# A change to a kernel

A Trainium2 kernel in raw Bass. Each change is traced through the code before it is run; then its result is given, and at the end why.

## The inputs

From the reference program:

~~~python
kernel_name = 'mk_xattn_ffn_d2_seqx_r8_28faa9'
~~~

The reference program's inputs, by name, type and shape:

~~~text
x: float32 [4, 512, 128]
ctx_1024: float32 [4, 77, 128]
mask_BxSxS2_ik0: int32 [4, 512, 77]
L0_xattn_fm_w: float32 [8, 8]
L0_xattn_fm_b: float32 [8]
L0_xattn_fc_w: float32 [128, 256]
L0_xattn_fc_b: float32 [128]
L0_ffn_gate_W: float32 [128, 8]
L0_ffn_W1: float32 [8, 128, 64]
L0_ffn_b1: float32 [8, 64]
L0_ffn_W2: float32 [8, 64, 128]
L0_ffn_b2: float32 [8, 128]
L0_ffn_Ws1: float32 [128, 64]
L0_ffn_bs1: float32 [64]
L0_ffn_Ws2: float32 [64, 128]
L0_ffn_bs2: float32 [128]
L0_ffn_route_scale: float32 []
L1_xattn_Wq: float32 [128, 128]
L1_xattn_bq: float32 [128]
L1_xattn_Wk: float32 [128, 128]
L1_xattn_bk: float32 [128]
L1_xattn_Wv: float32 [128, 128]
L1_xattn_bv: float32 [128]
L1_xattn_Wo: float32 [128, 128]
L1_xattn_bo: float32 [128]
L1_ffn_gate_w: float32 [8, 128]
L1_ffn_gate_up_w: float32 [8, 1024, 128]
L1_ffn_down_w: float32 [8, 128, 512]
~~~

## The kernel

This version passes the check below. Parts that the changes do not touch are left out, as marked.

~~~python
from contextlib import ExitStack
import concourse.bass as bass
from concourse import mybir
F32 = mybir.dt.float32
F32R = mybir.dt.float32r
BF16 = mybir.dt.bfloat16
I32 = mybir.dt.int32
ALU = mybir.AluOpType
ACT = mybir.ActivationFunctionType
AX = mybir.AxisListType
P = 128
NB, SEQ, D = 4, 512, 128
NI = SEQ // P
KEYS = 77
HEADS, HD, FD = 16, 8, 16
HH = HEADS // 2
HK = HH * KEYS
NC = -(-HK // P)
E0, H0 = 8, 64
E1, F1 = 8, 512
WR = 3
NT = NB * NI
CH = 2
ROWS = NT * P
NBLK = CH * NT + E1 - 1
EPS = 1e-5
BIG = 3.0e38
SCALE = float(D) ** -0.5
NJ = 2 * NC
LAG = 2
RING = 5
STEPS = NB * NJ + LAG
UNITS = 2 * NI
UNIT = HH * (FD + 1)
AV_BANKS = (3, 6, 7)
UNIT_GROUPS = ((0, 3), (3, 4), (4, 6), (6, 8))
EARLY = 2
HOT_DVE = 27
VAL_DVE = 8
XR = 4
UNROLL = 8
PACK = 6
LOOP0 = 4
LOOP1 = LOOP0 + (NBLK - 1 - LOOP0) // UNROLL * UNROLL
def max_banks(b, j):
    return 6 if b == 0 and j % 2 else 4
def chunks_of_step(m):
    c = m - LAG
    if not 0 < c < NB * NJ or c % NJ == 0:
        return []
    return [c - 1, c] if c % NJ == 1 else [c]
def chunk_rows(c):
    return min(P, HK - c * P)
def chunk_heads(c):
    first = c * P // KEYS
    last = (c * P + chunk_rows(c) - 1) // KEYS
    return first, last + 1
def two_layer_kernel(nc, A, out):
    with ExitStack() as ctx:
        def sem(name):
            return ctx.enter_context(nc.semaphore(name))
        def sb(name, shape, dt=F32, at=ctx):
            return at.enter_context(nc.sbuf_tensor(name, shape, dt))
        ps = ctx.enter_context(nc.psum_tensor("ps", [P, 8, 512], F32))
        bank = [ps[:, i, :] for i in range(8)]
# ... lines 66 to 111 left out
        KT = sb("KT", [P, NB * KEYS], at=l0)
        VT = sb("VT", [P, NB * KEYS], at=l0)
# ... lines 114 to 141 left out
        on = sb("on", [P, NI, HEADS * FD], at=l0)
        onT = sb("onT", [P, NI, 2, P], at=l0)
        l0.close()
        mlp = ExitStack()
        hraw = sb("hraw", [P, 2, SEQ], at=mlp)
        hg = sb("hg", [P, 2, 4, SEQ], at=mlp)
        hs = sb("hs", [H0, 2, SEQ], at=mlp)
        gT3 = sb("gT3", [3 * E0, NB, SEQ], BF16, at=mlp)
        mlp.close()
        r_hot = sb("r_hot", [P, CH * NT, P], BF16)
        b_val = sb("b_val", [P, CH * NT, 2, NBLK], BF16)
        slots = ExitStack()
        b_hot = sb("b_hot", [P, CH * NT, NBLK], BF16, at=slots)
        slots.close()
        gl = sb("gl", [P, 2, F1])
        hh = sb("hh", [P, 2, F1])
        hhT = sb("hhT", [P, 2, 4, P])
        xg = sb("xg", [P, XR, D])
        xghi = sb("xghi", [P, 2, P], F32R)
        xglo = sb("xglo", [P, 2, P], F32R)
        yb = sb("yb", [P, 2, D])
        sc = sb("sc", [P, 2, NI, KEYS])
        scm = sb("scm", [P, 2, NI])
        pr = sb("pr", [P, NB, NI, KEYS])
        prT = sb("prT", [KEYS, 2, SEQ])
        srec = sb("srec", [P, 2, NI])
        upn = sb("upn", [P, WR, 2 * F1])
        uphi = sb("uphi", [P, E1 * 2 * F1], F32R)
        uplo = sb("uplo", [P, E1 * 2 * F1], F32R)
        dnT = sb("dnT", [P, E1 * F1])
        onehot = sb("onehot", [P, CH, NT, E1])
        wgt = sb("wgt", [P, CH, NT])
        cnt = sb("cnt", [P, NT + 1, E1], BF16)
        lower = sb("lower", [P, P], BF16)
        onesb = sb("onesb", [P, P], BF16)
        before = sb("before", [P, E1, E1])
        iota_n = sb("iota_n", [P, E1, NT])
        iota_k = sb("iota_k", [P, NBLK])
        iota_r = sb("iota_r", [P, P], BF16)
        tile_q = sb("tile_q", [P, CH * NT], BF16)
        p_one = sb("p_one", [P, 1])
# ... lines 183 to 194 left out
        m_k = sc[0:1, :, :, :].rearrange("p s i k -> p (s i k)")[:, 0:NBLK * E1].rearrange("p (k e) -> p k e", e=E1)
        m_kf = sb("m_kf", [1, NBLK])
        blk_e = sb("blk_e", [1, NBLK], I32)
        m_pack = sb("m_pack", [1, NBLK])
        blk_es = sb("blk_es", [1, NBLK + PACK], I32)
        inv = sb("inv", [P, 2, NBLK])
        row_f = sb("row_f", [P, 3, NBLK])
        src_row = sb("src_row", [P, NBLK], I32)
        dst_row = sb("dst_row", [P, NBLK], I32)
        yc = dnT[:, :].rearrange("p (b c i d) -> p b c i d", b=NB, c=CH, i=NI)
        xn_dram = nc.dram_tensor("xn_dram", (ROWS, D), F32, kind="Internal").ap()
        y_dram = nc.dram_tensor("y_dram", (CH * ROWS + NBLK * P, D), F32, kind="Internal").ap()
        XT2 = (0, 1, 7, 1)
        XT3 = (5, 5, 5, 1)
        def load_sem(name):
            return sem("ld_" + name)
        ld_x = [load_sem(f"x{b}") for b in range(NB)]
        ld_ctx, ld_fm, ld_w, ld_small, ld_mask = (load_sem(n) for n in ("ctx", "fm", "w", "small", "mask"))
        ld_up = [load_sem(f"up{e}") for e in range(E1)]
        ld_dn = [load_sem(f"dn{e}") for e in range(E1)]
        stored = sem("stored")
        pool_ident, pool_const, pool_mask, pool_ind, pool_kb = (sem("pool_" + n) for n in ("ident", "const", "mask", "ind", "kb"))
        pool_kbf = sem("pool_kbf")
        pool_xb, pool_rstd = sem("pool_xb"), sem("pool_rstd")
        dve_c, dve_link = sem("dve_c"), sem("dve_link")
        pe_ctxT, pe_fm, pe_kz, pe_kv, pe_ak, pe_vt = (sem("pe_" + n) for n in ("ctxT", "fm", "kz", "kv", "ak", "vt"))
        dve_ctxT, dve_fmT, dve_Wz, dve_kf, dve_kb = (sem("dve_" + n) for n in ("ctxT", "fmT", "Wz", "kf", "kb"))
        act_kv, act_ak = (sem("act_" + n) for n in ("kv", "ak"))
        act_kf, act_vx = sem("act_kf"), sem("act_vx")
        dve_mv, dve_xn, pe_xT, xT_ready = sem("dve_mv"), sem("dve_xn"), sem("pe_xT"), sem("act_xT")
        dve_route = sem("dve_route")
        pe_z, act_qhi, act_q, dve_q = sem("pe_z"), sem("act_qhi"), sem("act_q"), sem("dve_q")
        pe_max, dve_max, dve_nm, pe_nmT, act_nmT = (sem(n) for n in ("pe_max", "dve_max", "dve_nm", "pe_nmT", "act_nmT"))
        pe_sc, act_ex, pe_av, dve_on, pe_onT, act_onT, pe_fc = (
            sem(n) for n in ("pe_sc", "act_ex", "pe_av", "dve_on", "pe_onT", "act_onT", "pe_fc"))
        dve_x = sem("dve_x")
        pe_lg, act_lg, dve_g, pe_gT, dve_gT, pe_G, pe_h, act_h, dve_hg, pe_y = (
            sem(n) for n in ("pe_lg", "act_lg", "dve_g", "pe_gT", "dve_gT", "pe_G", "pe_h", "act_h", "dve_hg", "pe_y"))
        pe_s1, dve_s1, act_s1, pe_pT, act_pT, pe_o1 = (sem(n) for n in ("pe_s1", "dve_s1", "act_s1", "pe_pT", "act_pT", "pe_o1"))
        act_uphi, dve_uplo = sem("act_uphi"), sem("dve_uplo")
        dve_cnt, pe_rank, dve_hot, pe_inv, dve_idx = (sem(n) for n in ("dve_cnt", "pe_rank", "dve_hot", "pe_inv", "dve_idx"))
        pe_xg, dve_xg, pe_up, act_gl, dve_h, pe_hT, act_hT, pe_y1, dve_y1 = (
            sem(n) for n in ("pe_xg", "dve_xg", "pe_up", "act_gl", "dve_h", "pe_hT", "act_hT", "pe_y1", "dve_y1"))
        dve_posf, dve_bhot, dve_rhot, pool_rhot = (sem(n) for n in ("dve_posf", "dve_bhot", "dve_rhot", "pool_rhot"))
        dve_bval, act_bval, pool_bval = (sem(n) for n in ("dve_bval", "act_bval", "pool_bval"))
        xn_stored = sem("xn_stored")
        gathered = [sem(f"gathered{r}") for r in range(XR)]
        scattered = [sem("scattered0"), sem("scattered1")]
        y_loaded = [sem(f"y_loaded{b}") for b in range(NB)]
        act_y, dve_y, dve_out, pool_out = sem("act_y"), sem("dve_y"), sem("dve_out"), sem("pool_out")
        x_dram = A["x"].rearrange("b (i p) d -> b p i d", p=P)
        out_dram = out.rearrange("b (i p) d -> b p i d", p=P)
        mask_dram = A["mask_BxSxS2_ik0"].rearrange("b (i p) k -> b p i k", p=P)
        def row(name):
            return A[name].rearrange("(a n) -> a n", a=1)
        def col(name):
            return A[name].rearrange("(n a) -> n a", a=1)
        def everywhere(name, n=P):
            return A[name].partition_broadcast(n)
        block = ctx.enter_context(nc.Block())
        N_SMALL = 14
        N_FM = 2
        N_W = 9
        @block.sync
        def _(sp):
            sp.dma_start(ctx_tok[:, :, :], A["ctx_1024"].rearrange("b k d -> k b d")).then_inc(ld_ctx, 16)
            sp.dma_start(fm[:, 0:HD], A["L0_xattn_fm_w"]).then_inc(ld_fm, 16)
            sp.dma_start(fm[:, HD:HD + 1], col("L0_xattn_fm_b")).then_inc(ld_fm, 16)
# ... lines 263 to 278 left out
            sp.dma_start(b1[:, :], A["L0_ffn_b1"].rearrange("(c a) h -> (a h) c", a=2),
                         allow_slow_non_contiguous=True).then_inc(ld_small, 16)
            sp.dma_start(bs1[:, :], col("L0_ffn_bs1")).then_inc(ld_small, 16)
            for t in range(3):
                sp.dma_start(b2[E0 * t:E0 * t + E0, :], A["L0_ffn_b2"]).then_inc(ld_small, 16)
            sp.dma_start(route_scale[:, :], A["L0_ffn_route_scale"].partition_broadcast(P)).then_inc(ld_small, 16)
            for b in range(NB):
                sp.dma_start(mask_i[:, b, :].rearrange("p (i k) -> p i k", i=NI), mask_dram[b]).then_inc(ld_mask, 16)
            sp.wait_ge(pe_fc, NB)
            sp.wait_ge(dve_on, len(UNIT_GROUPS) * NB)
            sp.wait_ge(act_onT, NB * NI)
            sp.wait_ge(pool_mask, 3)
            for e in range(E1):
                if e >= WR:
                    sp.wait_ge(dve_uplo, 2 * (e - WR + 1))
                sp.dma_start(upn[:, e % WR, :], A["L1_ffn_gate_up_w"][:, e, :]).then_inc(ld_up[e], 16)
                sp.dma_start(dnT[:, e * F1:(e + 1) * F1], A["L1_ffn_down_w"][:, e, :]).then_inc(ld_dn[e], 16)
            for b in range(NB):
                sp.wait_ge(dve_xn, (3 * NB + b + 1) * NI)
                sp.dma_start(xn_dram[b * SEQ:(b + 1) * SEQ, :].rearrange("(i p) d -> p i d", p=P), xn[:, b, :, :]).then_inc(xn_stored, 16)
            for s in range(2):
                sp.wait_ge(scattered[s], 16 * ((NBLK - s + 1) // 2))
            for b in range(NB):
                for c in range(CH):
                    sp.dma_start(yc[:, b, c, :, :],
                                 y_dram[c * ROWS + b * SEQ:c * ROWS + (b + 1) * SEQ, :].rearrange("(i p) d -> p i d", p=P))\
                        .then_inc(y_loaded[b], 16)
            for b in range(NB):
                if b < NB - 1:
                    sp.wait_ge(pool_out, b + 1)
                else:
                    sp.wait_ge(dve_out, 1)
                sp.dma_start(out_dram[b], x[:, b, :, :]).then_inc(stored, 16)
            sp.wait_ge(stored, 16 * NB)
        def wide(ap, *shape):
            return ap.to_broadcast(list(shape))
        @block.gpsimd
        def _(g):
            link = [0]
            def ordered(ins):
                link[0] += 1
                ins.then_inc(pool_const, 1)
                g.wait_ge(pool_const, link[0])
            def band(t, pattern, mult, width, base=0):
                ordered(g.affine_select(out=t, in_=t, compare_op=ALU.is_ge, fill=0.0, base=base,
                                        pattern=pattern, channel_multiplier=mult))
                ordered(g.affine_select(out=t, in_=t, compare_op=ALU.is_ge, fill=0.0, base=width - 1 - base,
                                        pattern=[[-s, n] for s, n in pattern], channel_multiplier=-mult))
            def layernorm_rstd(k):
                for b in range(NB):
                    g.wait_ge(dve_mv, k * NB + b + 1)
                    ordered(g.tensor_scalar(rstd[:, b, :], mv[:, b, :, 1], EPS, None, ALU.add))
                    g.tensor_tensor(rstd[:, b, :], rstd[:, b, :], neghalf[:, :], ALU.pow).then_inc(pool_rstd, 1)
            def add_bias(k):
                for b in range(NB):
                    if k == 0:
                        g.wait_ge(ld_x[b], 16)
                        g.wait_ge(ld_small, 16 * N_SMALL)
                    else:
                        g.wait_ge(dve_x, (k - 1) * NB + b + 1)
                    g.tensor_tensor(xb[:, b, :, :], x[:, b, :, :], wide(biases[:, k:k + 1, :], P, NI, D), ALU.add)\
                        .then_inc(pool_xb, 1)
# ... lines 341 to 348 left out
            band(isgn[:, :, 0, :], [[0, HH], [-1, HD]], 1, 1)
            g.tensor_scalar(isgn[:, :, 1, :], isgn[:, :, 0, :], -1.0, None, ALU.mult).then_inc(pool_mask, 1)
            g.tensor_scalar(mask16[:, 1, :], mask16[:, 0, :], -1.0, None, ALU.mult).then_inc(pool_mask, 1)
            ordered(g.memset(neghalf[:, :], -0.5))
            layernorm_rstd(0)
# ... lines 354 to 374 left out
            ordered(g.iota(iota8[:, :, :], pattern=[[0, NT], [-1, E0]], base=E0, channel_multiplier=0,
                           allow_small_or_imprecise_dtypes=True))
            for part in range(3):
                ordered(g.memset(selGt[:, part, :], 1.0))
# ... lines 379 to 399 left out
            layernorm_rstd(3)
            def const(t, value=None, **iota):
                if value is not None:
                    ordered(g.memset(t, value))
                else:
                    ordered(g.iota(t, allow_small_or_imprecise_dtypes=True, **iota))
            const(lower[:, :], 1.0)
            ordered(g.affine_select(out=lower[:, :], in_=lower[:, :], compare_op=ALU.is_gt, fill=0.0, base=0,
                                    pattern=[[1, P]], channel_multiplier=-1))
            const(onesb[:, :], 1.0)
            const(cnt[:, NT, :], 0.0)
            const(before[:, :, :], 1.0)
            ordered(g.affine_select(out=before[:, :, :], in_=before[:, :, :], compare_op=ALU.is_gt, fill=0.0, base=0,
                                    pattern=[[1, E1], [-1, E1]], channel_multiplier=0))
            const(iota_n[:, :, :], pattern=[[0, E1], [P, NT]], base=0, channel_multiplier=0)
            const(iota_k[:, :], pattern=[[1, NBLK]], base=0, channel_multiplier=0)
            const(iota_r[:, :], pattern=[[1, P]], base=0, channel_multiplier=0)
            const(tile_q[:, :], pattern=[[1, CH * NT]], base=0, channel_multiplier=0)
            const(p_one[:, :], pattern=[[0, 1]], base=1, channel_multiplier=1)
            g.iota(pad_row[:, :], pattern=[[P, NBLK]], base=CH * ROWS + 1, channel_multiplier=1,
                   allow_small_or_imprecise_dtypes=True).then_inc(pool_mask, 1)
            def gather(k):
                if k >= XR:
                    g.wait_ge(pe_xg, k - XR + 1)
                g.indirect_dma_start(xg[:, k % XR, :], None, xn_dram,
                                     bass.IndirectOffsetOnAxis(ap=src_row[:, k:k + 1], axis=0)).then_inc(gathered[k % XR], 16)
            def scatter(k):
                g.wait_ge(dve_y1, k + 1)
                g.indirect_dma_start(y_dram, bass.IndirectOffsetOnAxis(ap=dst_row[:, k:k + 1], axis=0),
                                     yb[:, k % 2, :], None).then_inc(scattered[k % 2], 16)
            g.wait_ge(dve_posf, 1)
            for n in range(HOT_DVE, CH * NT):
                if n == HOT_DVE + 2:
                    g.wait_ge(dve_bhot, 1)
                    g.tensor_tensor(b_val[:, VAL_DVE:, 0, :], b_hot[:, VAL_DVE:, :],
                                    wide(tile_q[:, VAL_DVE:].unsqueeze(2), P, CH * NT - VAL_DVE, NBLK), ALU.mult).then_inc(pool_bval, 1)
                g.tensor_scalar(r_hot[:, n, :], iota_r[:, :], m_posf[:, 0, n:n + 1], None, ALU.is_equal).then_inc(pool_rhot, 1)
            g.wait_ge(dve_idx, 1)
            g.wait_ge(xn_stored, 16 * NB)
            for k in range(NBLK):
                gather(k)
                if k >= XR + 2:
                    scatter(k - XR - 2)
            for k in range(NBLK - XR - 2, NBLK):
                scatter(k)
            for b in range(NB - 1):
                g.wait_ge(dve_y, (b + 1) * NI)
                g.wait_ge(act_y, (b + 1) * NI)
                g.tensor_tensor(x[:, b, :, :], x[:, b, :, :], yc[:, b, 1, :, :], ALU.add).then_inc(pool_out, 1)
        @block.vector
        def _(v):
            link = [0]
            routed = [0]
            def step(ins):
                if routed[0]:
                    routed[0] += 1
                    ins.then_inc(dve_route, 1)
                else:
                    link[0] += 1
                    ins.then_inc(dve_link, 1)
            def settle():
                if routed[0] > 1:
                    v.wait_ge(dve_route, routed[0] - 1)
                else:
                    v.wait_ge(dve_link, link[0])
            def layernorm_stats(b):
                for i in range(NI):
                    step(v.bn_stats(stats[:, b, i, :], x[:, b, i, :]))
                settle()
                for i in range(NI):
                    ins = v.bn_aggr(mv[:, b, i, :], stats[:, b, i, :])
                    if i < NI - 1:
                        step(ins)
                settle()
                ins.then_inc(dve_mv, 1)
            def layernorm_apply(k, b):
                v.wait_ge(pool_rstd, k * NB + b + 1)
                for i in range(NI):
                    v.tensor_scalar(xn[:, b, i, :], x[:, b, i, :], mv[:, b, i, 0:1], rstd[:, b, i:i + 1],
                                    ALU.subtract, ALU.mult).then_inc(dve_xn, 1)
            def first_best(t0, t1, src, best, onehot_):
                t, n = slice(t0, t1), t1 - t0
                def w(i):
                    return wide(r_m[:, i, t].unsqueeze(2), P, n, E0)
# ... lines 484 to 493 left out
            def second_best(t0, t1):
                t = slice(t0, t1)
                step(v.scalar_tensor_tensor(out=r_a[:, t, :], in0=r_o1[:, t, :], scalar=-BIG, in1=r_s[:, t, :],
                                            op0=ALU.mult, op1=ALU.add))
                settle()
                first_best(t0, t1, r_a, 2, r_o2)
            def best_weights(t0, t1):
                m, t = r_m, slice(t0, t1)
                step(v.tensor_tensor(m[:, 4, t], m[:, 0, t], m[:, 2, t], ALU.add))
                settle()
                step(v.reciprocal(m[:, 5, t], m[:, 4, t]))
                settle()
                step(v.tensor_tensor(m[:, 0, t], m[:, 0, t], m[:, 5, t], ALU.mult))
                step(v.tensor_tensor(m[:, 2, t], m[:, 2, t], m[:, 5, t], ALU.mult))
                settle()
# ... lines 509 to 546 left out
            def max_of(b, j):
                i, half = divmod(j, 2)
                pair = max_banks(b, j)
                v.wait_ge(pe_max, b * 2 * NI + j + 1)
                v.tensor_reduce(mx[:, b % 2, i, half * HH:half * HH + HH].rearrange("p (a h) -> p a h", a=2),
                                ps[:, pair:pair + 2, 0:HK // 2].rearrange("p a (h k) -> p a h k", h=HH // 2),
                                AX.X, ALU.max).then_inc(dve_max, 1)
            def negate_max(b):
# ... lines 555 to 557 left out
                m, r = mx[:, b % 2], nmr[:, b % 2]
                step(v.tensor_scalar(nm[:, b % 2, :, 0, :], m, -1.0, None, ALU.mult))
                settle()
                step(v.scalar_tensor_tensor(out=r, in0=m, scalar=-1.0, in1=nm[:, b % 2, :, 0, :], op0=ALU.mult, op1=ALU.subtract))
# ... lines 562 to 578 left out
            def gate_scores(part, t0, t1):
                t = slice(t0, t1)
                v.wait_ge(act_lg, part + 1)
                step(v.tensor_scalar(r_s[:, t, :], r_s[:, t, :], 1.0, None, ALU.add))
                settle()
                step(v.reciprocal(r_s[:, t, :], r_s[:, t, :]))
                settle()
                step(v.tensor_scalar(r_s[:, t, :], r_s[:, t, :], route_scale[:, 0:1], None, ALU.mult))
                settle()
            def gate_parts(t0, t1):
                t, n = slice(t0, t1), t1 - t0
                step(v.tensor_tensor(r_o1[:, t, :], r_o1[:, t, :], wide(r_m[:, 0, t].unsqueeze(2), P, n, E0), ALU.mult))
                step(v.tensor_tensor(r_o2[:, t, :], r_o2[:, t, :], wide(r_m[:, 2, t].unsqueeze(2), P, n, E0), ALU.mult))
# ... lines 592 to 601 left out
            def attention_out(b):
                v.wait_ge(pe_fc, b + 1)
                v.wait_ge(pool_xb, b + 1)
                v.tensor_tensor(x[:, b, :, :].rearrange("p i d -> p (i d)"), bank[0],
                                xb[:, b, :, :].rearrange("p i d -> p (i d)"), ALU.add).then_inc(dve_x, 1)
                v.wait_ge(dve_x, b + 1)
                layernorm_stats(b)
# ... lines 609 to 636 left out
            def copy_gates(b):
                v.wait_ge(pe_gT, b + 1)
                v.tensor_copy(gT3[:, b, :], bank[7].bitcast(BF16)[0:3 * E0, 0:SEQ]).then_inc(dve_gT, 1)
# ... lines 640 to 683 left out
            def low_weights(e):
                for c in range(2):
                    n = 2 * e + c
                    cols = slice(n * SEQ, (n + 1) * SEQ)
                    v.wait_ge(act_uphi, n + 1)
                    v.tensor_tensor(uplo[:, cols], upn[:, e % WR, c * SEQ:(c + 1) * SEQ], uphi[:, cols].bitcast(F32),
                                    ALU.subtract).then_inc(dve_uplo, 1)
# ... lines 691 to 758 left out
            settle()
            step(v.tensor_scalar(m_posi[:, 1, :], m_posi[:, 0, :], P - 1, None, ALU.bitwise_and))
            step(v.tensor_scalar(m_posi[:, 2, :], m_posi[:, 0, :], 7, None, ALU.logical_shift_right))
            settle()
            v.tensor_copy(m_posf[:, :, :], m_posi[:, 1:3, :]).then_inc(dve_posf, 1)
# ... lines 764 to 769 left out
            for n in range(HOT_DVE):
                v.tensor_scalar(r_hot[:, n, :], iota_r[:, :], m_posf[:, 0, n:n + 1], None, ALU.is_equal).then_inc(dve_rhot, 1)
            v.wait_ge(pe_inv, 1)
            step(v.tensor_copy(inv[:, :, :], bank[7][:, 0:2 * NBLK].rearrange("p (a k) -> p a k", a=2)))
            settle()
            q, u, row, t0, t1 = inv[:, 0, :], inv[:, 1, :], row_f[:, 0, :], row_f[:, 1, :], row_f[:, 2, :]
            step(v.scalar_tensor_tensor(out=row, in0=q, scalar=float(P), in1=u, op0=ALU.mult, op1=ALU.add))
            step(v.tensor_scalar(t0, q, float(NT), -float(ROWS), ALU.is_ge, ALU.mult))
            step(v.scalar_tensor_tensor(out=t1, in0=u, scalar=0.0, in1=pad_row[:, :], op0=ALU.is_equal, op1=ALU.mult))
            settle()
            step(v.scalar_tensor_tensor(out=t0, in0=row, scalar=-1.0, in1=t0, op0=ALU.add, op1=ALU.add))
            step(v.scalar_tensor_tensor(out=t1, in0=row, scalar=-1.0, in1=t1, op0=ALU.add, op1=ALU.add))
            settle()
            step(v.tensor_scalar(src_row[:, :], t0, 0.0, None, ALU.max))
            settle()
            v.tensor_copy(dst_row[:, :], t1).then_inc(dve_idx, 1)
            step(v.tensor_tensor(m_k[:, :, :], wide(m_ce[0:1, :].unsqueeze(1), 1, NBLK, E1),
                                 wide(iota_k[0:1, :].unsqueeze(2), 1, NBLK, E1), ALU.is_le))
            settle()
            step(v.tensor_reduce(m_kf[:, :], m_k[:, :, :], AX.X, ALU.add))
            settle()
            step(v.tensor_scalar(m_kf[:, :], m_kf[:, :], float(E1 - 1), None, ALU.min))
            settle()
            step(v.tensor_copy(blk_e[:, :], m_kf[:, :]))
            end = NBLK - PACK + 3
            body = slice(LOOP0, end)
            step(v.tensor_copy(m_pack[:, body], m_kf[:, LOOP0 - 2:end - 2]))
            for j in range(1, PACK):
                settle()
                step(v.scalar_tensor_tensor(out=m_pack[:, body], in0=m_kf[:, LOOP0 - 2 + j:end - 2 + j],
                                            scalar=float(E1 ** j), in1=m_pack[:, body], op0=ALU.mult, op1=ALU.add))
            settle()
            v.tensor_copy(blk_es[:, body], m_pack[:, body]).then_inc(dve_hot, 1)
            def split_xg(k, s):
                v.wait_ge(pe_xg, k + 1)
                v.tensor_copy(xghi[:, s, :], bank[7][:, 0:P]).then_inc(dve_xg, 1)
                v.wait_ge(dve_xg, 2 * k + 1)
                v.tensor_tensor(xglo[:, s, :], bank[7][:, 0:P], xghi[:, s, :].bitcast(F32), ALU.subtract).then_inc(dve_xg, 1)
            def gate_up(k, s, first=False):
                v.wait_ge(act_gl, k + 1)
                if not first:
                    v.wait_ge(pe_hT, k - 1)
                v.tensor_tensor(hh[:, s, :], gl[:, s, :], bank[2 + s], ALU.mult).then_inc(dve_h, 1)
            def copy_y(k, s, first=False):
                v.wait_ge(pe_y1, k + 1)
                if not first:
                    v.wait_ge(scattered[s], 8 * k - 8 * s)
                v.tensor_copy(yb[:, s, :], bank[6][:, 0:D]).then_inc(dve_y1, 1)
            def block_step(k, s, first=False):
                split_xg(k + 1, 1 - s)
                copy_y(k - 2, s, first)
                gate_up(k, s)
            split_xg(0, 0)
            for k in range(2):
                split_xg(k + 1, 1 - k)
                gate_up(k, k, first=True)
            for k in range(2, LOOP0):
                block_step(k, k % 2, first=True)
            with v.Fori(LOOP0, LOOP1, UNROLL) as k0:
                for j in range(UNROLL):
                    block_step(k0 + j, j % 2)
            for k in range(LOOP1, NBLK - 1):
                block_step(k, k % 2)
            gate_up(NBLK - 1, (NBLK - 1) % 2)
            for k in range(NBLK - 3, NBLK):
                copy_y(k, k % 2)
            for b in range(NB):
                v.wait_ge(y_loaded[b], 32)
                for i in range(NI):
                    v.scalar_tensor_tensor(out=x[:, b, i, :], in0=yc[:, b, 0, i, :], scalar=wgt[:, 0, b * NI + i:b * NI + i + 1],
                                           in1=x[:, b, i, :], op0=ALU.mult, op1=ALU.add).then_inc(dve_y, 1)
            b = NB - 1
            v.wait_ge(dve_y, NB * NI)
            v.wait_ge(act_y, NB * NI)
            v.tensor_tensor(x[:, b, :, :], x[:, b, :, :], yc[:, b, 1, :, :], ALU.add).then_inc(dve_out, 1)
        @block.scalar
        def _(s):
            def copy_xT(k, b, src):
                s.wait_ge(pe_xT, k * NB + b + 1)
                s.activation(xnT[:, b, :], src, ACT.Copy).then_inc(xT_ready, 1)
            for half in range(2):
                s.wait_ge(pe_kz, half + 1)
                s.wait_ge(dve_fmT, 1)
                s.activation(kf[:, half, :], bank[2 + half][:, 0:NB * KEYS], ACT.Exp, bias=fmT[:, HD:HD + 1]).then_inc(act_kf, 1)
            copy_xT(0, 0, bank[4])
            for b in range(NB):
# ... lines 856 to 885 left out
            def copy_nmT(b):
                s.wait_ge(pe_nmT, b + 1)
                s.activation(nmT[:, b % 2, :], bank[0].bitcast(BF16)[0:3 * HEADS, 0:SEQ], ACT.Copy).then_inc(act_nmT, 1)
            def copy_onT(b, pair):
                s.wait_ge(pe_onT, b * NI + 2 * pair + 2)
                s.activation(onT[:, 2 * pair:2 * pair + 2, :, :].rearrange("p i a t -> p (i a t)"),
                             bank[0], ACT.Copy).then_inc(act_onT, 2)
            def gate_exp(part, t0, t1):
                s.wait_ge(pe_lg, part + 1)
                s.activation(r_s[:, t0:t1, :], bank[0][:, t0 * E0:t1 * E0].rearrange("p (i e) -> p i e", i=t1 - t0),
                             ACT.Exp, scale=-1.0).then_inc(act_lg, 1)
# ... lines 897 to 933 left out
            def copy_weights(e):
                s.wait_ge(ld_up[e], 16)
                for c in range(2):
                    cols = slice((2 * e + c) * SEQ, (2 * e + c + 1) * SEQ)
                    s.activation(uphi[:, cols], upn[:, e % WR, c * SEQ:(c + 1) * SEQ], ACT.Copy).then_inc(act_uphi, 1)
            def softmax_exp(b):
                s.wait_ge(dve_s1, b + 1)
                s.activation(pr[:, b], sc[:, b % 2], ACT.Exp, scale=-SCALE).then_inc(act_s1, 1)
# ... lines 942 to 949 left out
            def copy_probs(b):
                s.wait_ge(pe_pT, b + 1)
                if b >= 2:
                    s.wait_ge(pe_o1, b - 1)
                s.activation(prT[:, b % 2, :], bank[1][0:KEYS, :], ACT.Copy).then_inc(act_pT, 1)
# ... lines 955 to 967 left out
            s.activation(b_val[:, :, 1, :], b_hot[:, :, :], ACT.Copy, scale=p_one[:, 0:1]).then_inc(act_bval, 1)
            def gelu(k, s_, first=False):
                s.wait_ge(pe_up, k + 1)
                if not first:
                    s.wait_ge(dve_h, k - 1)
                s.activation(gl[:, s_, :], bank[s_], ACT.Gelu).then_inc(act_gl, 1)
            def copy_hT(k, s_, first=False):
                s.wait_ge(pe_hT, k + 1)
                if not first:
                    s.wait_ge(pe_y1, k - 1)
                s.activation(hhT[:, s_, :, :].rearrange("p c t -> p (c t)"), bank[4], ACT.Copy).then_inc(act_hT, 1)
            gelu(0, 0, first=True)
            for k in range(1, LOOP0):
                gelu(k, k % 2, first=k < 2)
                copy_hT(k - 1, (k - 1) % 2, first=k < 3)
            with s.Fori(LOOP0, LOOP1, UNROLL) as k0:
                for j in range(UNROLL):
                    gelu(k0 + j, j % 2)
                    copy_hT(k0 + j - 1, 1 - j % 2)
            for k in range(LOOP1, NBLK):
                gelu(k, k % 2)
                copy_hT(k - 1, (k - 1) % 2)
# ... lines 990 to 997 left out
        def _(pe):
            def mm(out_, lhsT, rhs, start=True, stop=True):
                return pe.matmul(out_, lhsT, rhs, start=start, stop=stop, skip_group_check=True)
            def transpose_xn(k, b, dst):
                for i in range(NI):
                    pe.wait_ge(dve_xn, (k * NB + b) * NI + i + 1)
                    ins = pe.transpose(dst[:, i * P:(i + 1) * P], xn[:, b, i, :], ident[:, :])
                ins.then_inc(pe_xT, 1)
# ... lines 1006 to 1063 left out
            def turn_nm(b):
                pe.wait_ge(dve_nm, b + 1)
                if b >= 2:
                    pe.wait_ge(dve_x, b - 1)
                for i in range(NI):
                    ins = pe.transpose(bank[0].bitcast(BF16)[0:3 * HEADS, i * P:(i + 1) * P],
                                       nm[:, b % 2, i].rearrange("p a h -> p (a h)"), identb[:, :])
                ins.then_inc(pe_nmT, 1)
            def score_job(m):
                b, j = divmod(m, NJ)
                half, c = divmod(j, NC)
                rows = chunk_rows(c)
                cols = slice(c * P, c * P + rows)
                o = bank[1 + m % 2][0:rows, :]
                if j == 0:
                    pe.wait_ge(act_nmT, b + 1)
                if m >= 2:
                    pe.wait_ge(act_ex, m - 1)
                mm(o, sel[:, half, cols], nmT[:, b % 2, :], True, False)
                mm(o, kbhi[:, b, half, cols], qhi[:, b, half, :], False, False)
                mm(o, kblo[:, b, half, cols], qhi[:, b, half, :], False, False)
                mm(o, kbhi[:, b, half, cols], qlo[:, b, half, :], False, True).then_inc(pe_sc, 1)
            def gate_logits(b, last):
                pe.wait_ge(ld_small, 16 * N_SMALL)
                pe.wait_ge(xT_ready, NB + b + 1)
                for i in range(NI):
                    at = (b * NI + i) * E0
                    ins = mm(bank[0][:, at:at + E0], xnT[:, b, i * P:(i + 1) * P], gate0[:, :])
                if last:
                    ins.then_inc(pe_lg, 1)
            def turn_on(b, pair):
# ... lines 1095 to 1108 left out
            def project(b):
                pe.wait_ge(act_onT, (b + 1) * NI)
                for i in range(NI):
                    for a in range(2):
                        ins = mm(bank[0][:, i * D:(i + 1) * D], onT[:, i, a, :], fcT[:, a, :], a == 0, a == 1)
                ins.then_inc(pe_fc, 1)
            def value_job(n):
# ... lines 1116 to 1120 left out
                for i in range(NI):
# ... lines 1122 to 1125 left out
                    ins = mm(bank[AV_BANKS[u // 3]][:, at:at + (h1 - h0) * (FD + 1)],
                             ex[0:rows, n % RING, i * P:(i + 1) * P],
                             Vx[0:rows, 2 * b + half, c, h0:h1, :].rearrange("r h f -> r (h f)"),
                             start=c == 0 and u in (0, 3, 6), stop=False)
                ins.then_inc(pe_av, 1)
            pe.wait_ge(act_ak, 3)
# ... lines 1132 to 1149 left out
            for m in range(STEPS):
# ... lines 1151 to 1161 left out
                if 2 <= b < NB and j == 2:
                    gate_logits(b - 2, True)
                if 1 <= b < NB and j in (3, 4):
                    turn_on(b - 1, j - 3)
# ... lines 1166 to 1169 left out
            def turn_gates(b):
                pe.wait_ge(dve_g, min(b, EARLY) + 1)
                if b == 0:
                    pe.wait_ge(dve_on, len(UNIT_GROUPS) * NB)
                else:
                    pe.wait_ge(dve_gT, b)
                for i in range(NI):
                    ins = pe.transpose(bank[7].bitcast(BF16)[0:3 * E0, i * P:(i + 1) * P],
                                       g3[:, b * NI + i].rearrange("p a e -> p (a e)"), identb[:, :])
                ins.then_inc(pe_gT, 1)
            def hidden(b, c):
                n = 5 * b + c
                if n >= 2:
                    pe.wait_ge(act_h, n - 1)
                if c < 4:
                    mm(bank[1 + n % 2], W1[:, c * P:(c + 1) * P], xnT[:, b, :]).then_inc(pe_h, 1)
                else:
                    mm(bank[1 + n % 2][0:H0, :], Ws1[:, :], xnT[:, b, :]).then_inc(pe_h, 1)
            def spread_gates(b, c):
                m = 4 * b + c
                if c == 0:
                    pe.wait_ge(dve_gT, b + 1)
                if m >= 2:
                    pe.wait_ge(dve_hg, m - 1)
                mm(bank[3 + m % 2], selG[:, c, :], gT3[:, b, :]).then_inc(pe_G, 1)
            pe.wait_ge(pool_mask, 3)
            pe.wait_ge(act_ex, NB * NJ)
            for b in range(NB + 1):
# ... lines 1198 to 1220 left out
                if b >= 1:
# ... lines 1222 to 1226 left out
                    for i in range(NI):
                        o = bank[5 + p % 2][:, i * D:(i + 1) * D]
                        tok = slice(i * P, (i + 1) * P)
                        for c in range(4):
                            mm(o, hg[:, p % 2, c, tok], W2[:, c, :], c == 0, False)
                        mm(o, hs[:, p % 2, tok], Ws2[:, :], False, False)
                        for t in range(3):
                            ins = mm(o, gT3[:, p, tok], b2s[:, t, :], False, t == 2)
                    ins.then_inc(pe_y, 1)
            def warm(n):
                for _ in range(n):
                    mm(bank[3], identb[:, :], wide(identb[:, :].unsqueeze(1), P, 4, P))
            def scores1(b):
                warm(3)
                pe.wait_ge(xT_ready, 2 * NB + b + 1)
                if b >= 2:
                    pe.wait_ge(dve_s1, b - 1)
                for i in range(NI):
                    o = bank[4 + b % 2][:, i * KEYS:(i + 1) * KEYS]
                    ins = mm(o, xnT[:, b, i * P:(i + 1) * P], keyA[:, b * KEYS:(b + 1) * KEYS])
                ins.then_inc(pe_s1, 1)
            def turn_probs(b):
                warm(3)
                pe.wait_ge(act_s1, b + 1)
                if b >= 1:
                    pe.wait_ge(act_pT, b)
                else:
                    pe.wait_ge(xT_ready, 3 * NB)
                for i in range(NI):
                    ins = pe.transpose(bank[1][0:KEYS, i * P:(i + 1) * P], pr[:, b, i, :], ident[:, :])
                ins.then_inc(pe_pT, 1)
            def values1(b):
                warm(3)
                pe.wait_ge(act_pT, b + 1)
                pe.wait_ge(dve_x, 2 * NB + b)
                for t in range(NI):
                    pair, i = divmod(t, 2)
                    ins = mm(bank[6 + pair][:, i * (D + 1):(i + 1) * (D + 1)],
                             prT[:, b % 2, t * P:(t + 1) * P], Vo[:, b, :])
                ins.then_inc(pe_o1, 1)
            def turn_xn3(b):
                warm(3)
                if b == 0:
                    pe.wait_ge(dve_s1, NB)
                elif b < NB - 1:
                    pe.wait_ge(xT_ready, 3 * NB + b)
                else:
                    pe.wait_ge(act_pT, NB)
                transpose_xn(3, b, bank[XT3[b]])
            def expert_logits(b):
                warm(3)
                pe.wait_ge(xT_ready, 3 * NB + b + 1)
                for i in range(NI):
                    at = (b * NI + i) * E1
                    ins = mm(bank[4][:, at:at + E1], xnT[:, b, i * P:(i + 1) * P], gate1[:, :])
                if b == NB - 1:
                    ins.then_inc(pe_lg, 1)
# ... lines 1284 to 1309 left out
            rank = bank[6][:, 0:(NT + 1) * E1]
            mm(rank, lower[:, :], cnt[:, :, :].rearrange("p t e -> p (t e)"), True, False)
            for t in range(NT):
                left = NT - t
                ins = mm(rank[:, (t + 1) * E1:].rearrange("p (t e) -> p t e", e=E1), onesb[:, :],
                         wide(cnt[:, t:t + 1, :], P, left, E1), False, t == NT - 1)
            ins.then_inc(pe_rank, 1)
            for n in range(20, 32, 2):
# ... lines 1318 to 1337 left out
            warm(12)
            def turn_xg(k, r, first=False):
                pe.wait_ge(gathered[r], (k - r) * (16 // XR) + 16)
                if not first:
                    pe.wait_ge(dve_xg, 2 * k)
                pe.transpose(bank[7][:, 0:P], xg[:, r, :], ident[:, :]).then_inc(pe_xg, 1)
            def experts(k):
                packed = pe.value_load(blk_es[0:1, bass.ds(k, 1)], min_val=0, max_val=E1 ** PACK - 1)
                return [((packed // E1 ** j) % E1) * F1 for j in range(PACK)]
            def up(k, s, e, first=False):
                pe.wait_ge(dve_xg, 2 * k + 2)
                if not first:
                    pe.wait_ge(dve_h, k - 1)
                for a in range(2):
                    o = bank[2 * a + s]
                    cols = bass.ds(e * 2 + a * F1, F1)
                    mm(o, xghi[:, s, :], uphi[:, cols], True, False)
                    mm(o, xghi[:, s, :], uplo[:, cols], False, False)
                    ins = mm(o, xglo[:, s, :], uphi[:, cols], False, True)
                ins.then_inc(pe_up, 1)
            def turn_h(k, s, first=False):
                pe.wait_ge(dve_h, k + 1)
                if not first:
                    pe.wait_ge(act_hT, k)
                for c in range(4):
                    ins = pe.transpose(bank[4][:, c * P:(c + 1) * P], hh[:, s, c * P:(c + 1) * P], ident[:, :])
                ins.then_inc(pe_hT, 1)
            def down(k, s, e, first=False):
                pe.wait_ge(act_hT, k + 1)
                if not first:
                    pe.wait_ge(dve_y1, k)
                for c in range(4):
                    ins = mm(bank[6][:, 0:D], hhT[:, s, c, :], dnT[:, bass.ds(e + c * P, P)], c == 0, c == 3)
                ins.then_inc(pe_y1, 1)
            def block_step(k, j, e, e2, first=False):
                s = j % 2
                up(k, s, e)
                turn_xg(k + 1, (j + 1) % XR)
                down(k - 2, s, e2, first)
                turn_h(k - 1, 1 - s)
            pe.wait_ge(dve_uplo, 2 * E1)
            for e in range(E1):
                pe.wait_ge(ld_dn[e], 16)
            turn_xg(0, 0, first=True)
            turn_xg(1, 1)
            pe.wait_ge(dve_hot, 1)
            e = [pe.value_load(blk_e[0:1, 0:1], min_val=0, max_val=E1 - 1) * F1]
            up(0, 0, e[0], first=True)
            turn_xg(2, 2)
            e.append(pe.value_load(blk_e[0:1, 1:2], min_val=0, max_val=E1 - 1) * F1)
            up(1, 1, e[1], first=True)
            turn_h(0, 0, first=True)
            e += experts(LOOP0)
            for k in range(2, LOOP0):
                block_step(k, k, e[k], e[k - 2], first=k == 2)
            with pe.Fori(LOOP0, LOOP1, UNROLL) as k0:
                e = []
                for j in range(UNROLL + 2):
                    if j % PACK == 0:
                        columns = experts(k0 + j)
                    e.append(pe.snap(columns[j % PACK]))
                    if j >= 2:
                        block_step(k0 + j - 2, LOOP0 + j - 2, e[j], e[j - 2])
            last = NBLK - 1
            e = experts(last - PACK + 3)
            for k in range(LOOP1, last):
                block_step(k, k, e[k - last - 1], e[k - last - 3])
            up(last, last % 2, e[-1])
            turn_h(last - 1, 1 - last % 2)
            down(last - 2, last % 2, e[-3])
            turn_h(last, last % 2)
            down(last - 1, 1 - last % 2, e[-2])
            down(last, last % 2, e[-1])
_INS = ["x", "ctx_1024", "mask_BxSxS2_ik0", "L0_xattn_fm_w", "L0_xattn_fm_b", "L0_xattn_fc_w", "L0_xattn_fc_b",
        "L0_ffn_gate_W", "L0_ffn_W1", "L0_ffn_b1", "L0_ffn_W2", "L0_ffn_b2", "L0_ffn_Ws1", "L0_ffn_bs1", "L0_ffn_Ws2",
        "L0_ffn_bs2", "L0_ffn_route_scale", "L1_xattn_Wq", "L1_xattn_bq", "L1_xattn_Wk", "L1_xattn_bk", "L1_xattn_Wv",
        "L1_xattn_bv", "L1_xattn_Wo", "L1_xattn_bo", "L1_ffn_gate_w", "L1_ffn_gate_up_w", "L1_ffn_down_w"]
_TURNED = ("L1_xattn_Wk", "L1_xattn_Wv", "L1_xattn_Wo", "L1_ffn_gate_w")
def kernel(**inputs):
    import numpy as _np
    import concourse.bacc as _bacc
    from concourse import mybir as _mybir
    from concourse.bass_utils import run_bass_kernel_spmd as _run
    nc = _bacc.Bacc("TRN2", target_bir_lowering=False, num_devices=1)
    arrays, aps = {}, {}
    for name in _INS:
        a = _np.asarray(inputs[name])
        if name in _TURNED:
            a = a.T
        elif name == "L0_xattn_fc_w":
            a = a.T.reshape(2, P, D).transpose(1, 0, 2)
        elif name == "L1_ffn_gate_up_w":
            a = a.transpose(2, 0, 1)
        elif name == "L1_ffn_down_w":
            a = a.reshape(E1, D, 4, P).transpose(3, 0, 2, 1).reshape(P, E1, F1)
        a = _np.ascontiguousarray(a)
        if a.ndim == 0:
            a = a.reshape(1)
        arrays[f"in_{name}_dram"] = a
        aps[name] = nc.dram_tensor(f"in_{name}_dram", a.shape, _mybir.dt.from_np(a.dtype), kind="ExternalInput").ap()
    out = nc.dram_tensor("out_0_dram", (NB, SEQ, D), F32, kind="ExternalOutput").ap()
# ... lines 1439 to 1442 left out
~~~

## The check

Each version is built for the chip and then run in the instruction-level simulator with its race detector on. The run must end, and the outputs must be finite and agree with the reference within bounds. A version can fail by a data race, a semaphore race, a deadlock, NaN or inf, wrong values, a read of memory that it has not written, or a refusal by the build. The simulator fills memory that was never written with NaN and refuses most reads of bytes that still belong to an earlier tile.

## Change 1, to the kernel above

~~~diff
--- before.py
+++ after.py
@@ -38,10 +38,12 @@
 HOT_DVE = 27
 VAL_DVE = 8
 XR = 4
+YR = 4
+BACK = 3
 UNROLL = 8
 PACK = 6
 LOOP0 = 4
-LOOP1 = LOOP0 + (NBLK - 1 - LOOP0) // UNROLL * UNROLL
+LOOP1 = LOOP0 + (NBLK - 2 - LOOP0) // UNROLL * UNROLL
 def max_banks(b, j):
     return 6 if b == 0 and j % 2 else 4
 def chunks_of_step(m):
@@ -159,7 +161,7 @@
         xg = sb("xg", [P, XR, D])
         xghi = sb("xghi", [P, 2, P], F32R)
         xglo = sb("xglo", [P, 2, P], F32R)
-        yb = sb("yb", [P, 2, D])
+        yb = sb("yb", [P, YR, D])
         sc = sb("sc", [P, 2, NI, KEYS])
         scm = sb("scm", [P, 2, NI])
         pr = sb("pr", [P, NB, NI, KEYS])
@@ -239,7 +241,7 @@
         dve_bval, act_bval, pool_bval = (sem(n) for n in ("dve_bval", "act_bval", "pool_bval"))
         xn_stored = sem("xn_stored")
         gathered = [sem(f"gathered{r}") for r in range(XR)]
-        scattered = [sem("scattered0"), sem("scattered1")]
+        scattered = [sem(f"scattered{r}") for r in range(YR)]
         y_loaded = [sem(f"y_loaded{b}") for b in range(NB)]
         act_y, dve_y, dve_out, pool_out = sem("act_y"), sem("dve_y"), sem("dve_out"), sem("pool_out")
         x_dram = A["x"].rearrange("b (i p) d -> b p i d", p=P)
@@ -296,8 +298,8 @@
             for b in range(NB):
                 sp.wait_ge(dve_xn, (3 * NB + b + 1) * NI)
                 sp.dma_start(xn_dram[b * SEQ:(b + 1) * SEQ, :].rearrange("(i p) d -> p i d", p=P), xn[:, b, :, :]).then_inc(xn_stored, 16)
-            for s in range(2):
-                sp.wait_ge(scattered[s], 16 * ((NBLK - s + 1) // 2))
+            for s in range(YR):
+                sp.wait_ge(scattered[s], 16 * ((NBLK - s + YR - 1) // YR))
             for b in range(NB):
                 for c in range(CH):
                     sp.dma_start(yc[:, b, c, :, :],
@@ -426,7 +428,7 @@
             def scatter(k):
                 g.wait_ge(dve_y1, k + 1)
                 g.indirect_dma_start(y_dram, bass.IndirectOffsetOnAxis(ap=dst_row[:, k:k + 1], axis=0),
-                                     yb[:, k % 2, :], None).then_inc(scattered[k % 2], 16)
+                                     yb[:, k % YR, :], None).then_inc(scattered[k % YR], 16)
             g.wait_ge(dve_posf, 1)
             for n in range(HOT_DVE, CH * NT):
                 if n == HOT_DVE + 2:
@@ -438,9 +440,9 @@
             g.wait_ge(xn_stored, 16 * NB)
             for k in range(NBLK):
                 gather(k)
-                if k >= XR + 2:
-                    scatter(k - XR - 2)
-            for k in range(NBLK - XR - 2, NBLK):
+                if k >= XR + 4:
+                    scatter(k - XR - 4)
+            for k in range(NBLK - XR - 4, NBLK):
                 scatter(k)
             for b in range(NB - 1):
                 g.wait_ge(dve_y, (b + 1) * NI)
@@ -791,12 +793,12 @@
             step(v.tensor_scalar(m_kf[:, :], m_kf[:, :], float(E1 - 1), None, ALU.min))
             settle()
             step(v.tensor_copy(blk_e[:, :], m_kf[:, :]))
-            end = NBLK - PACK + 3
+            end = NBLK - PACK + BACK + 1
             body = slice(LOOP0, end)
-            step(v.tensor_copy(m_pack[:, body], m_kf[:, LOOP0 - 2:end - 2]))
+            step(v.tensor_copy(m_pack[:, body], m_kf[:, LOOP0 - BACK:end - BACK]))
             for j in range(1, PACK):
                 settle()
-                step(v.scalar_tensor_tensor(out=m_pack[:, body], in0=m_kf[:, LOOP0 - 2 + j:end - 2 + j],
+                step(v.scalar_tensor_tensor(out=m_pack[:, body], in0=m_kf[:, LOOP0 - BACK + j:end - BACK + j],
                                             scalar=float(E1 ** j), in1=m_pack[:, body], op0=ALU.mult, op1=ALU.add))
             settle()
             v.tensor_copy(blk_es[:, body], m_pack[:, body]).then_inc(dve_hot, 1)
@@ -810,29 +812,34 @@
                 if not first:
                     v.wait_ge(pe_hT, k - 1)
                 v.tensor_tensor(hh[:, s, :], gl[:, s, :], bank[2 + s], ALU.mult).then_inc(dve_h, 1)
-            def copy_y(k, s, first=False):
+            def copy_y(k, r, first=False):
                 v.wait_ge(pe_y1, k + 1)
                 if not first:
-                    v.wait_ge(scattered[s], 8 * k - 8 * s)
-                v.tensor_copy(yb[:, s, :], bank[6][:, 0:D]).then_inc(dve_y1, 1)
-            def block_step(k, s, first=False):
-                split_xg(k + 1, 1 - s)
-                copy_y(k - 2, s, first)
-                gate_up(k, s)
-            split_xg(0, 0)
+                    v.wait_ge(scattered[r], (k - r) * (16 // YR))
+                v.tensor_copy(yb[:, r, :], bank[5 + r % 2][:, 0:D]).then_inc(dve_y1, 1)
+            def block_step(k, j, first=False):
+                split_xg(k + 2, j % 2)
+                gate_up(k, j % 2)
+                copy_y(k - BACK, (j - BACK) % YR, first)
             for k in range(2):
-                split_xg(k + 1, 1 - k)
-                gate_up(k, k, first=True)
-            for k in range(2, LOOP0):
-                block_step(k, k % 2, first=True)
-            with v.Fori(LOOP0, LOOP1, UNROLL) as k0:
+                split_xg(k, k)
+            for k in range(BACK):
+                split_xg(k + 2, k % 2)
+                gate_up(k, k % 2, first=k < 2)
+            block_step(BACK, BACK, first=True)
+            with v.Fori(LOOP0, LOOP0 + UNROLL, UNROLL) as k0:
                 for j in range(UNROLL):
-                    block_step(k0 + j, j % 2)
-            for k in range(LOOP1, NBLK - 1):
-                block_step(k, k % 2)
-            gate_up(NBLK - 1, (NBLK - 1) % 2)
-            for k in range(NBLK - 3, NBLK):
-                copy_y(k, k % 2)
+                    block_step(k0 + j, LOOP0 + j, first=j < YR - 1)
+            with v.Fori(LOOP0 + UNROLL, LOOP1, UNROLL) as k0:
+                for j in range(UNROLL):
+                    block_step(k0 + j, LOOP0 + j)
+            for k in range(LOOP1, NBLK):
+                if k + 2 < NBLK:
+                    split_xg(k + 2, k % 2)
+                gate_up(k, k % 2)
+                copy_y(k - BACK, (k - BACK) % YR)
+            for k in range(NBLK - BACK, NBLK):
+                copy_y(k, k % YR)
             for b in range(NB):
                 v.wait_ge(y_loaded[b], 32)
                 for i in range(NI):
@@ -1362,52 +1369,52 @@
                 for c in range(4):
                     ins = pe.transpose(bank[4][:, c * P:(c + 1) * P], hh[:, s, c * P:(c + 1) * P], ident[:, :])
                 ins.then_inc(pe_hT, 1)
-            def down(k, s, e, first=False):
+            def down(k, j, e, first=False):
                 pe.wait_ge(act_hT, k + 1)
                 if not first:
-                    pe.wait_ge(dve_y1, k)
+                    pe.wait_ge(dve_y1, k - 1)
                 for c in range(4):
-                    ins = mm(bank[6][:, 0:D], hhT[:, s, c, :], dnT[:, bass.ds(e + c * P, P)], c == 0, c == 3)
+                    ins = mm(bank[5 + j % 2][:, 0:D], hhT[:, j % 2, c, :], dnT[:, bass.ds(e + c * P, P)], c == 0, c == 3)
                 ins.then_inc(pe_y1, 1)
-            def block_step(k, j, e, e2, first=False):
-                s = j % 2
-                up(k, s, e)
-                turn_xg(k + 1, (j + 1) % XR)
-                down(k - 2, s, e2, first)
-                turn_h(k - 1, 1 - s)
+            def block_step(k, j, e, e3):
+                up(k, j % 2, e)
+                turn_xg(k + 2, (j + 2) % XR)
+                down(k - BACK, j - BACK, e3, first=j < BACK + 2)
+                turn_h(k - 1, (j - 1) % 2)
             pe.wait_ge(dve_uplo, 2 * E1)
             for e in range(E1):
                 pe.wait_ge(ld_dn[e], 16)
             turn_xg(0, 0, first=True)
             turn_xg(1, 1)
             pe.wait_ge(dve_hot, 1)
-            e = [pe.value_load(blk_e[0:1, 0:1], min_val=0, max_val=E1 - 1) * F1]
-            up(0, 0, e[0], first=True)
-            turn_xg(2, 2)
-            e.append(pe.value_load(blk_e[0:1, 1:2], min_val=0, max_val=E1 - 1) * F1)
-            up(1, 1, e[1], first=True)
-            turn_h(0, 0, first=True)
-            e += experts(LOOP0)
-            for k in range(2, LOOP0):
-                block_step(k, k, e[k], e[k - 2], first=k == 2)
+            e = []
+            for k in range(BACK):
+                e.append(pe.value_load(blk_e[0:1, k:k + 1], min_val=0, max_val=E1 - 1) * F1)
+                up(k, k % 2, e[k], first=k < 2)
+                turn_xg(k + 2, (k + 2) % XR)
+                if k >= 1:
+                    turn_h(k - 1, (k - 1) % 2, first=k < 2)
+            e.append(pe.value_load(blk_e[0:1, BACK:BACK + 1], min_val=0, max_val=E1 - 1) * F1)
+            block_step(BACK, BACK, e[BACK], e[0])
             with pe.Fori(LOOP0, LOOP1, UNROLL) as k0:
                 e = []
-                for j in range(UNROLL + 2):
+                for j in range(UNROLL + BACK):
                     if j % PACK == 0:
                         columns = experts(k0 + j)
                     e.append(pe.snap(columns[j % PACK]))
-                    if j >= 2:
-                        block_step(k0 + j - 2, LOOP0 + j - 2, e[j], e[j - 2])
+                    if j >= BACK:
+                        block_step(k0 + j - BACK, LOOP0 + BACK + j, e[j], e[j - BACK])
             last = NBLK - 1
-            e = experts(last - PACK + 3)
-            for k in range(LOOP1, last):
-                block_step(k, k, e[k - last - 1], e[k - last - 3])
-            up(last, last % 2, e[-1])
-            turn_h(last - 1, 1 - last % 2)
-            down(last - 2, last % 2, e[-3])
+            e = experts(last - PACK + BACK + 1)
+            for k in range(LOOP1, NBLK):
+                up(k, k % 2, e[k - last - 1])
+                if k + 2 < NBLK:
+                    turn_xg(k + 2, (k + 2) % XR)
+                down(k - BACK, k - BACK, e[k - BACK - last - 1])
+                turn_h(k - 1, (k - 1) % 2)
             turn_h(last, last % 2)
-            down(last - 1, 1 - last % 2, e[-2])
-            down(last, last % 2, e[-1])
+            for k in range(NBLK - BACK, NBLK):
+                down(k, k, e[k - last - 1])
 _INS = ["x", "ctx_1024", "mask_BxSxS2_ik0", "L0_xattn_fm_w", "L0_xattn_fm_b", "L0_xattn_fc_w", "L0_xattn_fc_b",
         "L0_ffn_gate_W", "L0_ffn_W1", "L0_ffn_b1", "L0_ffn_W2", "L0_ffn_b2", "L0_ffn_Ws1", "L0_ffn_bs1", "L0_ffn_Ws2",
         "L0_ffn_bs2", "L0_ffn_route_scale", "L1_xattn_Wq", "L1_xattn_bq", "L1_xattn_Wk", "L1_xattn_bk", "L1_xattn_Wv",
~~~

### Trace

1. Hunks in order.
 - Constants: YR=4, BACK=3, new LOOP1 formula.
 - `yb` goes from 2 to 4 slots.
 - `scattered` becomes four semaphores, with new totals in the SP waits.
 - `scatter` uses slot and semaphore k % 4, and its lag behind `gather` grows from 6 to 8.
 - Packing of `m_pack`/`blk_es` is shifted by BACK.
 - DVE: `split_xg` runs two blocks ahead, `copy_y` three behind, with `yb` slot r and bank 5 + r % 2. The Fori is split in two.
 - PE: `down` alternates banks 5 and 6. `block_step` calls `turn_xg(k + 2, (j + 2) % XR)`. Prologue, loop and tail are rewritten.

2. Constants. NBLK = 2*16+8-1 = 39. Old LOOP1 = 4 + 34//8*8 = 36; new LOOP1 = 4 + 33//8*8 = 36. The PE loop runs k0 = 4, 12, 20, 28. The DVE loops run k0 = 4, then 12, 20, 28. Trip counts agree.

3. Packing. `end` = 39-6+3+1 = 37, so `body` = 4..36. The in0 slices run from m_kf[1:34] up to m_kf[6:39], inside 39. Entry k packs blocks k-3..k+2. The loop reads `experts(k0)` and `experts(k0+6)`, at most entry 34. The tail reads entry 36, which holds blocks 33..38. At k=36, `e[k - last - 1]` = e[-3] is block 36, and the `down` entry e[-6] is block 33. Expert numbers are right.

4. Scatter side. SP waits for 16*((39-s+3)//4), which gives 160, 160, 160, 144. Blocks per slot are 10, 10, 10, 9, so these match. `copy_y(4, 0)` waits for scattered[0] >= 16, which is scatter(0). The first DVE loop skips this wait for j<3, meaning blocks 1, 2, 3, whose slots are fresh. The second loop skips nothing. Closed.

5. Could `split_xg(k+2)` overwrite the `xghi` slot that `up(k)` still reads? It waits for pe_xg >= k+3. `turn_xg(k+2)` stands after `up(k)` on PE, and the Trainium skill's TensorE page states that matmuls complete in program order. Safe. Bank 7 is rewritten only after `pe.wait_ge(dve_xg, 2 * k)`.

6. PE/DVE bank agreement in `down`. The prologue `down(0, 0)` writes bank 5, and `copy_y(0, 0)` reads bank 5. In the loop at k=4, the PE argument is LOOP0+BACK+3 = 10, so `down(1, 7)` writes bank 6. The DVE has r = (4-3)%4 = 1, also bank 6. Parity holds because the argument is k+6. `first=j < BACK + 2` is false for 10..17, so the wait for dve_y1 >= k-4 always stands in the loop, and it protects the bank. `copy_hT(k-1)` waits for pe_y1 >= k-2, met by `down(k-3)`, which precedes `turn_h(k-1)`. No cycle there.

7. The same argument also picks the gather slot modulo 4: does k+6 preserve it? `block_step(k0 + j - BACK, LOOP0 + BACK + j, e[j], e[j - BACK])` starts at j=3 with k=4 and argument 10. It calls `turn_xg(6, (10 + 2) % 4)`, which is slot 0. `gather(6)` wrote `xg[:, k % XR, :]`, slot 2. An offset of 6 is even but not a multiple of 4, so the slot is wrong by two. The prologue slots 0, 1, 2, 3, 0, 1 for blocks 0..5 are right, so the error begins in the first loop step.

8. What the wrong wait does. `pe.wait_ge(gathered[r], (k - r) * (16 // XR) + 16)` with k=6, r=0 asks for 40. Slot 0 has 16 from each of gathers 0, 4 and 8. Gather 8 needs pe_xg >= 5, and pe_xg reaches 6, so the semaphore reaches 48 and PE goes on. It transposes block 8's rows as block 6. For k+2 = 7, 8, 9 the waits are again 40, met during gathers 9, 10 and 11. The values are already wrong, but the kernel keeps moving. The Trainium skill's DMA page also says that an intermediate count does not tell which bytes have landed, so 40 out of 48 is a weak guard for the read.

9. Side effect on gather order. gather(10) writes slot 2 once pe_xg >= 7, that is after `turn_xg(6)`. That transpose waited on gathered[0], so nothing has waited for gather(6) into slot 2. The DMA page states that two DMAs on one queue are not ordered, so these two writes have no completion order. gather(7) and gather(11) are alike. Whether the race detector reports two DMAs of one queue is not shown.

10. Middle trip, k0=12. `turn_xg(14, 0)` asks gathered[0] for 14*4+16 = 72, met during the fifth gather of slot 0, block 16. That gather needs pe_xg >= 13, already 14. Before it, scatter(7) needs dve_y1 >= 8, supplied by `down(7)` at k=10. Progress continues, always two blocks ahead.

11. Last trip, k0=28.
 - k=33: argument 15, `turn_xg(35, 1)` asks for 34*4+16 = 152. Slot 1 gets gathers 1..37, ten of them, 160. Met.
 - k=34: argument 16, `turn_xg(36, 2)` asks for 152. Slot 2 gets 2..38, total 160. Met.
 - k=35: argument 17, `turn_xg(37, 3)` asks for (37-3)*4+16 = 152. Slot 3 gets gathers 3, 7, ..., 35, nine of them, 144. There is no block 39. PE waits for ever.
 DVE then waits in `split_xg(37)` for pe_xg >= 38, Pool waits on dve_y1, and SP waits on `scattered`.

12. Remaining places. The tail passes k itself as the argument, so its slots would be right, but it is never reached. `yb` grows by 1024 bytes per partition and two semaphores are added; the full totals cannot be formed from the printed lines. Bank 5's last readers before `down(0)` lie partly in left-out lines, so nothing rests on them.

13. Weighing. The slot argument LOOP0+BACK+j is off by 6, which breaks the modulo-4 gather ring. Three consequences follow: wrong rows, slot overwrites between gathers with no completion wait, and an unreachable wait for 152 when the total is 144. The hang is certain on every schedule and comes before any output is stored, so the wrong values would never be compared. The unordered gathers and the intermediate count of 40 come earlier in time and could be reported first as a race. The forecast is a hang, with a data race as the main alternative.

Verdict before the run: it deadlocks (chance of passing: 2 in 100).

### Result

The version failed with a semaphore race.

~~~text
SemaphoreRace: PE (I-4201) waits for semaphore $213 gathered0 >= 40, which can be met part-way through Pool (I-404) (incremented it to 48): on hardware the wait may pass before all of it has landed.
~~~

## Trying a fix

Steps 7 and 8 found this: the PE wait gathered0 >= 40 is turn_xg(6, 0), whose argument 10 selects slot 0 instead of 2. Pool I-404, likely gather(8), raises the semaphore from 32 to 48, so 40 lies inside that DMA's increments.

~~~diff
--- before.py
+++ after.py
@@ -1404,5 +1404,5 @@
                     e.append(pe.snap(columns[j % PACK]))
                     if j >= BACK:
-                        block_step(k0 + j - BACK, LOOP0 + BACK + j, e[j], e[j - BACK])
+                        block_step(k0 + j - BACK, LOOP0 + UNROLL + j - BACK, e[j], e[j - BACK])
             last = NBLK - 1
             e = experts(last - PACK + BACK + 1)
~~~

Arguments become 12 to 19, congruent to the block modulo 4, and even offsets keep banks 5 and 6 matched. Block 6 waits on slot 2 for 32, block 37 on slot 1 for 160. All stay above BACK + 2, so the dve_y1 wait in down survives every trip. Space and totals do not change. The remaining risk is the tail, never reached before, and bank 5's users in left-out lines; both look small. Chance of passing: 90 in 100.

The patched version passed the check.

The run confirms the forecast: with arguments 12 to 19 the slot, the semaphore and the block agree, and the tail completes. The patch cures the fault and gives up nothing of the change. The try's hedge on bank 5's users rests on left-out lines; the pass raised nothing there. The patched version was not run on a chip.

## Why change 1 failed

The deciding rule is in the message and in the Trainium skill's DMA page: only the full increment of 16 says that the data landed. Before the change the loop passed `LOOP0 + j - 2` beside block `k0 + j - 2`. `LOOP0`, every `k0` and `UNROLL` are multiples of 4, so that argument named the block's own slot.

A chip would be harmed too: PE transposes slot 0, which holds another block's rows and may be partly landed. Further on, block 37 would be sent to slot 3 in place of its own slot 1 and wait there for 152, a count that `gathered3` never reaches, as step 11 works out (not run).

The trace in hindsight. The ranking in step 13 went wrong. Step 8 had computed 40 against 48, which is the message exactly, but called it "a weak guard for the read" and let "the kernel keeps moving". Step 13 then ranked the hang first because it is "certain on every schedule". The partial wait is equally certain, since each finished gather leaves `gathered0` at a multiple of 16, and it is met at the first loop step, long before k=35. Step 13 did say that the count of 40 could be reported first as a race, but it named only a data race as the alternative and ranked it below the hang.

What would have shown it: 40 is no multiple of 16, while `then_inc(gathered[k % XR], 16)` is the only increment, and a wait that an increment can meet part-way is a semaphore race.

The recounted numbers of steps 9 to 11 hold. The patched version has neither of those faults: in the last step of its PE loop, k=35, block 37 uses slot 1 and waits for 160, the total of ten gathers.

To carry over. When a loop index is passed separately to choose a ring slot, check that it equals the block number modulo the ring size, not just modulo 2. A wait for a value that is no multiple of 16, on a semaphore raised only by DMAs in steps of 16, can be met part-way through one DMA. That is a semaphore race unless something else already makes the waiting engine wait for the whole of that DMA; here nothing does, and the wait comes before any later hang.
